# A change to a kernel

A Trainium2 kernel in Tile for eight cores. Each change is traced through the code before it is run; then its result is given, and at the end why.

## The reference

~~~python
import numpy as np
import jax
import jax.numpy as jnp
def _softmax(x, axis=-1):
    return jax.nn.softmax(x, axis=axis)
def _gelu(x):
    return jax.nn.gelu(x, approximate=True)
def _silu(x):
    return jax.nn.silu(x)
def _sigmoid(x):
    return jax.nn.sigmoid(x)
def _layernorm(x, axis=-1, eps=1e-05):
    m = jnp.mean(x, axis=axis, keepdims=True)
    v = jnp.var(x, axis=axis, keepdims=True)
    return (x - m) / jnp.sqrt(v + eps)
def _scatter_add(tgt, idx, src, axis=0):
    return tgt.at[idx].add(src)
def _segment_sum(src, seg, n):
    return jax.ops.segment_sum(src, seg, n)
kernel_name = 'mk_seq_preln_d1_jaxref_r8_70b0e6'
def setup_float32(seed: int=0):
    np.random.seed(seed)
    _w = jnp.asarray
    def _L0_attn_setup():
        import jax, jax.numpy as jnp
        import numpy as np
        B, S, E = (2, 256, 256)
        H = 16
        D = E // H
        def _rope(x):
            s, d = (x.shape[1], x.shape[3])
            pos = jnp.arange(s, dtype=jnp.float32)[:, None]
            theta = jnp.repeat(-jnp.arange(0, d, 2, dtype=jnp.float32) / d, 2)
            theta = jnp.power(10000.0, theta)
            angles = pos * theta[None, :]
            cos = jnp.cos(angles)[None, :, None, :]
            sin = jnp.sin(angles)[None, :, None, :]
            x_shift = jnp.stack((-x[..., 1::2], x[..., ::2]), axis=-1).reshape(x.shape)
            return x * cos + x_shift * sin
        key = jax.random.key(0)
        ks = jax.random.split(key, 9)
        sc = 1.0 / np.sqrt(E)
        return {'x': jax.random.normal(ks[0], (B, S, E), jnp.float32), 'Wq': jax.random.normal(ks[1], (E, E), jnp.float32) * sc, 'bq': jax.random.normal(ks[2], (E,), jnp.float32) * 0.01, 'Wk': jax.random.normal(ks[3], (E, E), jnp.float32) * sc, 'bk': jax.random.normal(ks[4], (E,), jnp.float32) * 0.01, 'Wv': jax.random.normal(ks[5], (E, E), jnp.float32) * sc, 'bv': jax.random.normal(ks[6], (E,), jnp.float32) * 0.01, 'Wo': jax.random.normal(ks[7], (E, E), jnp.float32) * sc, 'bo': jax.random.normal(ks[8], (E,), jnp.float32) * 0.01}
    _L0_attn_in = _L0_attn_setup()
    def _L0_ffn_setup():
        import jax, jax.numpy as jnp
        import numpy as np
        B, S, H, I = (1, 64, 256, 768)
        def _quantized_matmul(x, w, scale):
            wq = w.astype(jnp.float8_e4m3fn).astype(x.dtype)
            y = jnp.einsum('bsi,io->bso', x, wq)
            return y * scale
        key = jax.random.key(0)
        ks = jax.random.split(key, 7)
        return {'x': jax.random.normal(ks[0], (B, S, H), dtype=jnp.float32), 'gate_w': jax.random.normal(ks[1], (H, I), dtype=jnp.float32) * 0.02, 'up_w': jax.random.normal(ks[2], (H, I), dtype=jnp.float32) * 0.02, 'down_w': jax.random.normal(ks[3], (I, H), dtype=jnp.float32) * 0.02, 'gate_scale': jax.random.uniform(ks[4], (I,), dtype=jnp.float32, minval=0.5, maxval=1.5), 'up_scale': jax.random.uniform(ks[5], (I,), dtype=jnp.float32, minval=0.5, maxval=1.5), 'down_scale': jax.random.uniform(ks[6], (H,), dtype=jnp.float32, minval=0.5, maxval=1.5)}
    _L0_ffn_in = _L0_ffn_setup()
    _d = {'L0_attn_x': _L0_attn_in['x'], 'L0_attn_Wq': _L0_attn_in['Wq'], 'L0_attn_bq': _L0_attn_in['bq'], 'L0_attn_Wk': _L0_attn_in['Wk'], 'L0_attn_bk': _L0_attn_in['bk'], 'L0_attn_Wv': _L0_attn_in['Wv'], 'L0_attn_bv': _L0_attn_in['bv'], 'L0_attn_Wo': _L0_attn_in['Wo'], 'L0_attn_bo': _L0_attn_in['bo'], 'L0_ffn_gate_w': _L0_ffn_in['gate_w'], 'L0_ffn_up_w': _L0_ffn_in['up_w'], 'L0_ffn_down_w': _L0_ffn_in['down_w'], 'L0_ffn_gate_scale': _L0_ffn_in['gate_scale'], 'L0_ffn_up_scale': _L0_ffn_in['up_scale'], 'L0_ffn_down_scale': _L0_ffn_in['down_scale']}
    _x0 = _d['L0_attn_x']
    _d['L0_attn_x'] = jax.random.normal(jax.random.fold_in(jax.random.key(0), 1), (1, 1024, 256), dtype=_x0.dtype)
    del _x0
    return _d
def reference_float32(L0_attn_x, L0_attn_Wq, L0_attn_bq, L0_attn_Wk, L0_attn_bk, L0_attn_Wv, L0_attn_bv, L0_attn_Wo, L0_attn_bo, L0_ffn_gate_w, L0_ffn_up_w, L0_ffn_down_w, L0_ffn_gate_scale, L0_ffn_up_scale, L0_ffn_down_scale):
    def _L0_attn_ref(x, Wq, bq, Wk, bk, Wv, bv, Wo, bo):
        import jax, jax.numpy as jnp
        import numpy as np
        B, S, E = (2, 256, 256)
        H = 16
        D = E // H
        def _rope(x):
            s, d = (x.shape[1], x.shape[3])
            pos = jnp.arange(s, dtype=jnp.float32)[:, None]
            theta = jnp.repeat(-jnp.arange(0, d, 2, dtype=jnp.float32) / d, 2)
            theta = jnp.power(10000.0, theta)
            angles = pos * theta[None, :]
            cos = jnp.cos(angles)[None, :, None, :]
            sin = jnp.sin(angles)[None, :, None, :]
            x_shift = jnp.stack((-x[..., 1::2], x[..., ::2]), axis=-1).reshape(x.shape)
            return x * cos + x_shift * sin
        b, s, e = x.shape
        xq = (jnp.einsum('bse,fe->bsf', x, Wq) + bq).reshape(b, s, H, D)
        xk = (jnp.einsum('bse,fe->bsf', x, Wk) + bk).reshape(b, s, H, D)
        xv = (jnp.einsum('bse,fe->bsf', x, Wv) + bv).reshape(b, s, H, D)
        xq = _rope(xq)
        xk = _rope(xk)
        scores = jnp.einsum('bqhd,bkhd->bhqk', xq, xk) / jnp.sqrt(jnp.float32(D))
        causal = jnp.triu(jnp.ones((s, s), bool), k=1)
        scores = jnp.where(causal[None, None], -jnp.inf, scores)
        attn = jax.nn.softmax(scores, axis=-1)
        out = jnp.einsum('bhqk,bkhd->bqhd', attn, xv).reshape(b, s, e)
        return jnp.einsum('bse,fe->bsf', out, Wo) + bo
    def _L0_ffn_ref(x, gate_w, up_w, down_w, gate_scale, up_scale, down_scale):
        import jax, jax.numpy as jnp
        import numpy as np
        B, S, H, I = (1, 64, 256, 768)
        def _quantized_matmul(x, w, scale):
            wq = w.astype(jnp.float8_e4m3fn).astype(x.dtype)
            y = jnp.einsum('bsi,io->bso', x, wq)
            return y * scale
        gate = jax.nn.silu(_quantized_matmul(x, gate_w, gate_scale))
        up = _quantized_matmul(x, up_w, up_scale)
        fuse = gate * up
        return _quantized_matmul(fuse, down_w, down_scale)
    x = L0_attn_x
    x = x + _L0_attn_ref(_layernorm(x, axis=-1), L0_attn_Wq, L0_attn_bq, L0_attn_Wk, L0_attn_bk, L0_attn_Wv, L0_attn_bv, L0_attn_Wo, L0_attn_bo)
    x = x + _L0_ffn_ref(_layernorm(x, axis=-1), L0_ffn_gate_w, L0_ffn_up_w, L0_ffn_down_w, L0_ffn_gate_scale, L0_ffn_up_scale, L0_ffn_down_scale)
    return x
_drawn_inputs = setup_float32
def setup_float32(seed=0):
    import zlib
    import numpy as np
    out = dict(_drawn_inputs(seed))
    spreads = {}
    factors = {'L0_attn_bq': 33.177,
     'L0_attn_bk': 31.291,
     'L0_attn_bv': 5.721,
     'L0_attn_bo': 5.959,
     'L0_ffn_gate_scale': 5.342,
     'L0_ffn_up_scale': 6.194,
     'L0_ffn_down_scale': 6.024}
    for name, (base, spread) in spreads.items():
        noise = np.random.default_rng([zlib.crc32(name.encode()), seed]).standard_normal(out[name].shape)
        drawn = base * np.exp(spread * noise) if base else spread * noise
        out[name] = jnp.asarray(drawn.astype(out[name].dtype))
    for name, factor in factors.items():
        out[name] = (out[name] * factor).astype(out[name].dtype)
    return out
def setup_inputs():
    return {k: jnp.asarray(v).astype(jnp.bfloat16) for k, v in setup_float32(0).items()}
def reference(**inputs):
    out = reference_float32(**{k: v.astype(jnp.float32) for k, v in inputs.items()})
    return jax.tree.map(lambda v: v.astype(jnp.bfloat16), out)
~~~

## The kernel

This version passes the check below.

~~~python
import numpy as np
import ml_dtypes
from contextlib import ExitStack
import concourse.bass as bass
from concourse import mybir
from concourse.libnrt import CoreAddress, get_dma_mask_from_physical, logical_to_physical_core_id
BF = mybir.dt.bfloat16
F32 = mybir.dt.float32
I16 = mybir.dt.int16
ALU = mybir.AluOpType
ACTF = mybir.ActivationFunctionType
NORM2_MAX = 240.0 ** 2
G8 = [list(range(8))]
ALL8 = ("core_a", "core_b", "hbm")
NH, E, FI = 16, 256, 768
def input_shard_spec():
    return {"L0_attn_x": (None, ALL8, None)}
def _const_tables():
    hm = np.zeros((128, 8, 128), np.float32)
    for p in range(128):
        hm[p, p // 16] = 1.0
    d = np.arange(128) % 16
    theta = np.power(10000.0, -(d // 2 * 2).astype(np.float64) / 16.0).astype(np.float32)
    sign = np.where(d % 2 == 0, -1.0, 1.0)
    slot = np.arange(128)
    per = []
    for r in range(8):
        mask = (slot[:, None] <= 8 * np.arange(16)[None, :] + r).astype(np.float64)
        ang = ((128 * r + slot)[None, :].astype(np.float32) * theta[:, None]).astype(np.float64)
        per.append(np.concatenate([np.cos(ang), np.sin(ang) * sign[:, None], mask], axis=1))
    b = lambda a: a.astype(ml_dtypes.bfloat16)
    cen = (np.eye(256) - 1.0 / 256).reshape(2, 128, 256).transpose(1, 0, 2).reshape(128, 512)
    shm = np.where(np.arange(1031)[None, :] - 7 <= 8 * slot[:, None], 0.0, -1e30)
    return b(shm), b(np.concatenate([hm.reshape(128, 1024), cen], axis=1)), b(np.concatenate(per, axis=0))
def kernel(tc, ins, outs):
    nc = tc.nc
    out = outs[0]
    shm_np, hm_np, tab_np = _const_tables()
    shm_d = nc.inline_tensor(shm_np, name="shifted_mask")
    hm_d = nc.inline_tensor(hm_np, name="head_tab")
    tab_d = nc.inline_tensor(tab_np, name="core_tab")
    V, S, P, G, SP = nc.vector, nc.scalar, nc.tensor, nc.gpsimd, nc.sync
    with ExitStack() as st:
        sb = st.enter_context(tc.sbuf_pool(name="sb", bufs=1))
        ps = st.enter_context(tc.psum_pool(name="ps", bufs=1))
        T = lambda shape, dt, name: sb.tile(shape, dt, name=name)
        B = lambda bank, shape, dt, name, off=0: ps.tile(shape, dt, name=name, offset=2048 * bank + off)
        st.enter_context(tc.manual_schedule())
        x_sb = T([128, E], BF, "x_sb"); xs = T([128, 2, E], BF, "xs"); xq_sb = T([128, 2, E], BF, "xq_sb"); bob = T([128, E], BF, "bob")
        tab = T([128, 272], BF, "tab"); ident = T([128, 128], BF, "ident"); hmc = T([128, 1536], BF, "hmc")
        hmx = hmc[:, 0:1024].rearrange("p (h q) -> p h q", h=8)
        cen = hmc[:, 1024:1536].rearrange("p (t e) -> p t e", t=2)
        wk = T([128, 2, E], BF, "wk"); wq = T([128, 2, E], BF, "wq")
        wv = T([128, 2, E], BF, "wv"); wo = T([128, 2, E], BF, "wo")
        brow = T([128, 3, E], BF, "brow"); brs = T([128, 2, E], BF, "brs"); scl = T([128, 384], BF, "scl"); uscol = T([128, 1], BF, "uscol"); usb = T([128, 1], F32, "usb")
        fw = T([128, 768], BF, "fw")
        wt = lambda n: ins[n][:, :].rearrange("(t p) e -> p t e", p=128)
        row = lambda n: ins[n][:].rearrange("(o f) -> o f", o=1)
        V.memset(brow[:], 0.0)
        SP.dma_start(out=x_sb[:], in_=ins["L0_attn_x"][0])
        SP.dma_start(out=bob[:], in_=row("L0_attn_bo").broadcast_to([128, E]))
        S.dma_start(out=wq[:], in_=wt("L0_attn_Wq"))
        S.dma_start(out=wk[:], in_=wt("L0_attn_Wk"))
        for i, b in enumerate(("bq", "bk", "bv")):
            G.dma_start(out=brow[0:1, i, :], in_=row("L0_attn_" + b))
        pid = SP.partition_id()
        S.dma_start(out=wv[:], in_=wt("L0_attn_Wv"))
        SP.dma_start(out=tab[:], in_=tab_d[bass.ds(pid * 128, 128), :])
        SP.dma_start(out=hmc[:], in_=hm_d[:, :])
        SP.dma_start(out=wo[:], in_=wt("L0_attn_Wo"))
        ti = SP.snap(pid * 3 // 4)
        SP.dma_start(out=fw[:, 0:256].rearrange("p (k c) -> p k c", k=2), in_=wt("L0_ffn_gate_w").rearrange("p k (t c) -> t p k c", t=6)[bass.ds(ti, 1)].rearrange("o p k c -> (o p) k c"))
        SP.dma_start(out=fw[:, 256:512].rearrange("p (k c) -> p k c", k=2), in_=wt("L0_ffn_up_w").rearrange("p k (t c) -> t p k c", t=6)[bass.ds(ti, 1)].rearrange("o p k c -> (o p) k c"))
        SP.dma_start(out=fw[:, 512:768], in_=ins["L0_ffn_down_w"][bass.ds(ti * 128, 128), :])
        SP.dma_start(out=scl[:, 0:128], in_=row("L0_ffn_gate_scale")[:, bass.ds(ti * 128, 128)].broadcast_to([128, 128]))
        SP.dma_start(out=uscol[:], in_=ins["L0_ffn_up_scale"][bass.ds(ti * 128, 128)].rearrange("(f o) -> f o", o=1))
        SP.dma_start(out=scl[:, 128:384], in_=row("L0_ffn_down_scale").broadcast_to([128, E]))
        mask = tab[:, 256:272]
        negm = T([128, 1024], BF, "negm")
        dz = T([128, 512], BF, "dz"); V.memset(dz[:], 0.0)
        mhalf = T([128, 1], F32, "mhalf"); V.memset(mhalf[:], -0.5)
        dum = T([128, 1], F32, "dum")
        S.activation(dum[:], mhalf[:], ACTF.Exp)
        onef = T([128, 128], BF, "onef"); V.memset(onef[:], 1.0)
        ones = onef[0:1, :]
        G.affine_select(out=ident[:], in_=onef[:], compare_op=ALU.is_equal, fill=0.0, base=0, pattern=[[-1, 128]], channel_multiplier=1)
        vp = T([128, NH, 17], BF, "vp")
        V.memset(vp[:, :, 16:17], 1.0)
        Pt = [T([128, 8, 128], BF, "P%d" % R) for R in range(8)]
        V.memset(Pt[4][:, :, 0:64], 0.0)
        V.memset(brs[:], 0.0)
        for R in (1, 2, 3):
            V.memset(Pt[R][:, :, 0:16 * R], 0.0)
        dmy = B(7, [128, 512], F32, "dmy")
        def spin(n, w=512, d=None):
            for _ in range(n):
                P.matmul((d or dmy)[:, 0:w], lhsT=dz[:, 0:128], rhs=dz[:, 0:w], start=True, stop=True)
        def ln_stats(src, nm):
            stt = T([128, 6], F32, nm + "s"); mv = T([128, 2], F32, nm + "mv")
            ve = T([128, 1], F32, nm + "ve"); rs = T([128, 1], F32, nm + "rs")
            V.bn_stats(stt[:], src)
            V.bn_aggr(mv[:], stt[:])
            V.tensor_scalar(ve[:], mv[:, 1:2], 1e-5, None, ALU.add)
            G.tensor_tensor(rs[:], ve[:], mhalf[:], ALU.pow)
            return mv, rs
        def ln_apply(dst, src, st_):
            V.tensor_scalar(dst, src, st_[0][:, 0:1], st_[1][:], ALU.subtract, ALU.mult)
        swp = lambda ap: ap.rearrange("p (i s) -> p i s", s=2)[:, :, ::-1]
        def w_transpose(p, w, t):
            for k in range(2):
                P.transpose(p[:, k, :], w[:, t, k * 128:(k + 1) * 128], ident[:])
        def bias_mm(p, bi, half):
            for s in range(2):
                P.matmul(p[:, s, :], lhsT=(brs if s else brow)[:, bi, half * 128:half * 128 + 128], rhs=onef[:], start=(s == 0), stop=False, skip_group_check=True)
        def proj(p, wT, half):
            for s in range(2):
                for k in range(2):
                    P.matmul(p[:, s, :], lhsT=wT[half][s][:, k, :], rhs=xnT[:, k, :], start=False, stop=(k == 1), skip_group_check=True)
        kg = [T([128, 8, 128], BF, "kg%d" % i) for i in range(2)]
        qg = [T([128, 128], BF, "qg%d" % i) for i in range(2)]
        vg = T([128, 8, NH * 17], BF, "vg")
        gug = T([128, 8, 512], BF, "gug"); o1g = T([128, 8, 256], BF, "o1g"); dng = T([128, 8, E], BF, "dng")
        ng = T([128, 8, 32], BF, "ng")
        ccm = tc.collective(replica_groups=G8, shared_outs=[xq_sb[:], kg[0][0:64], kg[0][64:128], qg[0][:], qg[1][:], kg[1][:], vg[:], ng[:], gug[:], o1g[:], dng[:]], sems=9)
        cc = ccm.__enter__()
        sems = cc.sems
        arriving = {}
        def bcast(i, dst, src, **kw):
            inc, dsts = arriving.get(i, (0, []))
            arriving[i] = (inc + cc.remote_dma_broadcast_einops(dst, src, remote_sem=sems[i], **kw), dsts + [dst])
        def acquire(i):
            cc.wait_inc(sems[i], arriving[i][0], acquire=arriving[i][1])
        wTs = {n: [[T([128, 2, 128], BF, "%sT%d%d" % (n, t, s)) for s in range(2)] for t in range(2)] for n in ("wq", "wk")}
        def evac_half(n, t, p):
            S.copy(wTs[n][t][0][:], p[:])
            S.copy(wTs[n][t][1][:].rearrange("p k (i s) -> p k i s", s=2), p[:].rearrange("p k (i s) -> p k i s", s=2)[:, :, :, ::-1])
        spin(5)
        stk = ln_stats(x_sb[:], "lnk")
        xn = T([128, E], BF, "xn"); xnT = T([128, 2, 128], BF, "xnT")
        for R in (7, 6):
            G.memset(Pt[R][:, :, 0:16 * R], 0.0)
        ln_apply(xn[:], x_sb[:], stk)
        V.tensor_copy(brs[0:1].rearrange("p k (i s) -> p (k i) s", s=2), swp(brow[0:1, 0:2, :].rearrange("p k f -> p (k f)")))
        pwT = [B(i, [128, 2, 128], BF, "pw%d" % i) for i in range(4)]
        wl = (("wq", 0, wq), ("wk", 0, wk), ("wq", 1, wq), ("wk", 1, wk))
        def w_prep(i):
            n, t, w = wl[i]
            w_transpose(pwT[i], w, t)
            evac_half(n, t, pwT[i])
        w_prep(0)
        spin(1, 256)
        w_prep(1)
        w_prep(2)
        pq = [B(4, [128, 2, 128], F32, "pq0"), B(0, [128, 2, 128], F32, "pq1")]
        pk = [B(5, [128, 2, 128], F32, "pk0"), B(1, [128, 2, 128], F32, "pk1")]
        xp = B(6, [128, 2, 128], BF, "xp")
        for k in range(2):
            P.transpose(xp[:, k, :], xn[:, k * 128:(k + 1) * 128], ident[:])
        sxb = T([128, 1], F32, "sxb"); mxb = T([128, 1], F32, "mxb")
        V.scalar_tensor_tensor(xs[:, 0, :], x_sb[:], 1.0, bob[:], ALU.mult, ALU.add, accum_out=sxb[:])
        V.tensor_copy(xnT[:], xp[:])
        V.tensor_scalar(mxb[:], sxb[:], 1.0 / E, None, ALU.mult)
        V.tensor_scalar(xs[:, 1, :], xs[:, 0, :], mxb[:], None, ALU.subtract)
        bcast(0, xq_sb[:].rearrange("p t e -> p (t e)"), xs[:].rearrange("p t e -> p (t e)"), rearrange="R (c S) f -> S (R c) f", sizes={"c": 16, "S": 8})
        fe = T([128, 768], BF, "fe"); fq = T([128, 768], BF, "fq")
        w_prep(3)
        bias_mm(pq[0], 0, 0)
        bias_mm(pk[0], 1, 0)
        kT = [T([128, 128], BF, "kT%d" % i) for i in range(2)]
        qs = [T([128, 8, 16], BF, "qs%d" % i) for i in range(2)]
        t_ = {}
        def rmul(p, nm):
            t_[nm] = T([128, 2, 128], BF, "r" + nm)
            V.tensor_tensor(t_[nm][:], p[:], tab[:, 0:256].rearrange("p (s q) -> p s q", s=2), ALU.mult)
        def radd(dst, nm):
            r = (lambda ap: ap.rearrange("p (c s) -> p c s", s=8)) if nm[0] == "q" else (lambda ap: ap)
            V.tensor_tensor(dst, r(t_[nm][:, 0, :]), r(t_[nm][:, 1, :]), ALU.add)
        A2A = dict(rearrange="R p (S c) -> S p (R c)", sizes={"S": 8, "c": 16})
        qbd = [[T([128, 4, 128], BF, "qbd%d%d" % (i, g)) for g in range(2)] for i in range(2)]
        def expand(half):
            for hg in range(2):
                V.tensor_tensor(qbd[half][hg][:], qg[half][:].unsqueeze(1).broadcast_to([128, 4, 128]), hmx[:, 4 * hg:4 * hg + 4, :], ALU.mult)
        proj(pq[0], wTs["wq"], 0)
        rmul(pq[0], "q0")
        proj(pk[0], wTs["wk"], 0)
        rmul(pk[0], "k0")
        radd(qs[0][:].rearrange("p s c -> p c s"), "q0")
        radd(kT[0][:], "k0")
        bcast(1, qg[0][:], qs[0][:].rearrange("p s c -> p (s c)"), **A2A)
        for i, rows in enumerate((slice(0, 64), slice(64, 128))):
            bcast(2 + i, kg[0][rows], kT[0][rows, :], repeat="R p f -> S p R f")
        wvT = T([128, 2, E], BF, "wvT"); woT = T([128, 2, E], BF, "woT"); woc = T([128, 2, E], BF, "woc")
        pwv = B(6, [128, 2, 2, 128], BF, "pwv")
        for t in range(2):
            w_transpose(pwv[:, t], wv, t)
        S.copy(wvT[:].rearrange("p k (t f) -> p t k f", t=2), pwv[:])
        bias_mm(pq[1], 0, 1)
        bias_mm(pk[1], 1, 1)
        proj(pq[1], wTs["wq"], 1)
        rmul(pq[1], "q1")
        proj(pk[1], wTs["wk"], 1)
        rmul(pk[1], "k1")
        acquire(1)
        expand(0)
        pwo = B(2, [128, 2, 2, 128], BF, "pwo"); pwc = B(6, [128, 2, E], F32, "pwc")
        for t in range(2):
            w_transpose(pwo[:, t], wo, t)
        S.copy(woT[:].rearrange("p k (t f) -> p t k f", t=2), pwo[:])
        pv = B(7, [128, E], F32, "pv")
        P.matmul(pv[:], lhsT=onef[:], rhs=brow[:, 2, :], start=True, stop=False)
        for k in range(2):
            P.matmul(pv[:], lhsT=xnT[:, k, :], rhs=wvT[:, k, :], start=False, stop=(k == 1))
        for k in range(2):
            for t in range(2):
                P.matmul(pwc[:, k, :], lhsT=wo[:, t, k * 128:(k + 1) * 128], rhs=cen[:, t, :], start=(t == 0), stop=(t == 1))
        S.copy(vp[:, :, 0:16], pv[:].rearrange("p (h d) -> p h d", d=16))
        S.copy(woc[:], pwc[:])
        G.memset(Pt[5][:, :, 0:80], 0.0)
        bcast(0, vg[:], vp[:].rearrange("p h d -> p (h d)"), repeat="R p f -> S p R f")
        radd(qs[1][:].rearrange("p s c -> p c s"), "q1")
        radd(kT[1][:], "k1")
        bcast(7, qg[1][:], qs[1][:].rearrange("p s c -> p (s c)"), **A2A)
        bcast(4, kg[1][:], kT[1][:], repeat="R p f -> S p R f")
        nrm = T([128, 32], BF, "nrm"); sq = [T([128, 128], BF, "sq%d" % i) for i in range(4)]
        for i, v in enumerate((kT[0][:], kT[1][:], qs[0][:].rearrange("p s c -> p (s c)"), qs[1][:].rearrange("p s c -> p (s c)"))):
            G.tensor_tensor(sq[i][:], v, v, ALU.mult)
        V.tensor_scalar(fe[:].bitcast(I16), fw[:].bitcast(I16), 0x7F80, None, ALU.bitwise_and)
        V.tensor_scalar(fe[:], fe[:], 2.0 ** -6, 24.0, ALU.max, ALU.mult)
        G.tensor_copy(usb[:], uscol[:])
        xbc = xq_sb[:, 1, :]
        def x_bo(p):
            P.matmul(p, lhsT=ident[:], rhs=xq_sb[:, 0, :], start=True, stop=True)
        po = [B(6, [128, 8, 17], F32, "po0"), None]
        def po_zero(half):
            P.matmul(po[half][:].rearrange("p h d -> p (h d)"), lhsT=dz[:, 0:128], rhs=dz[:, 0:136], start=True, stop=True)
        f2 = lambda t: t[:, 0:256].rearrange("p (k c) -> p k c", k=2)
        round_ops = [
            lambda: V.tensor_tensor(fw[:], fw[:], fe[:], ALU.add),
            lambda: (G.tensor_tensor(fw[:, 0:256], fw[:, 0:256], fe[:, 0:256], ALU.subtract),
                     G.tensor_tensor(fq[:, 256:512], fw[:, 256:512], fe[:, 256:512], ALU.subtract),
                     G.tensor_tensor(fw[:, 512:768], fw[:, 512:768], fe[:, 512:768], ALU.subtract)),
            lambda: V.tensor_tensor(f2(fq), f2(fw), scl[:, 0:128].unsqueeze(1).broadcast_to([128, 2, 128]), ALU.mult),
            lambda: V.scalar_tensor_tensor(fq[:, 512:768], fw[:, 512:768], usb[:], scl[:, 128:384], ALU.mult, ALU.mult),
        ]
        chunks = [(0, c) for c in ((4,), (0,), (1, 7), (2, 6), (3, 5))] + [(1, c) for c in ((0,), (1, 7), (2, 6), (3, 5), (4,))]
        SLB = (4, 2, 0)
        wocT = T([128, 2, 128], BF, "wocT"); o1w = T([128, 256], BF, "o1w")
        def woc_transposed():
            pt = B(7, [128, 2, 128], F32, "pwocT")
            for k in range(2):
                for t in range(2):
                    P.matmul(pt[:, k, :], lhsT=cen[:, t, k * 128:(k + 1) * 128], rhs=wo[:, t, 128:256], start=(t == 0), stop=(t == 1))
            V.tensor_copy(wocT[:], pt[:])
        def o1_weights():
            pt = B(7, [128, 256], F32, "po1w")
            for u in range(2):
                for k in range(2):
                    P.matmul(pt[:, u * 128:u * 128 + 128], lhsT=wocT[:, k, :], rhs=fq[:, u * 256 + k * 128:u * 256 + (k + 1) * 128], start=(k == 0), stop=(k == 1))
            V.tensor_copy(o1w[:], pt[:])
        sviews = {}
        def smm(c):
            half, Rs = chunks[c]
            one = Rs == (4,)
            Sp = B(SLB[c % 3], [128, 2, 256 if one else 512], F32, "S%d" % c)
            off = 0
            views = []
            for R in Rs:
                w = 128 - 16 * R
                for hg in range(2):
                    P.matmul(Sp[:, hg, off:off + 4 * w].rearrange("p (h q) -> p h q", h=4), lhsT=kg[half][:, R, :],
                             rhs=qbd[half][hg][:, :, 16 * R:], start=c != 9 or hg == 0, stop=True, skip_group_check=c == 9)
                for hg in range(2 if c == 9 else 0):
                    P.matmul(Sp[:, hg, off:off + 4 * w].rearrange("p (h q) -> p h q", h=4)[:, :, 0:16], lhsT=ident[:], rhs=mneg[:], start=False, stop=True, skip_group_check=True)
                views.append((R, Sp[:, :, off:off + 4 * w].rearrange("p g (h q) -> p g h q", h=4)))
                off += 4 * w
            sviews[c] = views
        def smm_split(c, hg):
            R, rows = chunks[c][1][0], slice(0, 128 if hg else 64)
            w = 128 - 16 * R
            Sp = B(SLB[c] + hg, [128, 4, w], F32, "S%d%d" % (c, hg))
            P.matmul(Sp[:], lhsT=kg[0][rows, R, :], rhs=qbd[0][hg][rows, :, 16 * R:], start=True, stop=True)
            sviews[c, hg] = Sp
        def exps_split(c, hg):
            R = chunks[c][1][0]
            S.activation(Pt[R][:, 4 * hg:4 * hg + 4, 16 * R:], sviews[c, hg][:], ACTF.Exp, scale=0.25)
        def exps(c):
            for R, v in sviews[c]:
                S.activation(Pt[R][:, :, 16 * R:].rearrange("p (g h) q -> p g h q", g=2), v, ACTF.Exp, scale=0.25)
        def masks(c):
            for R in chunks[c][1]:
                dg = Pt[R][:, :, 16 * R:16 * R + 16]
                V.tensor_tensor(dg, dg, mask.unsqueeze(1).broadcast_to([128, 8, 16]), ALU.mult)
        def scores(c):
            smm(c); exps(c); masks(c)
        def pvs(c):
            half, Rs = chunks[c]
            for R in Rs:
                for h in range(8):
                    P.matmul(po[half][:, h, :], lhsT=Pt[R][:, h, :], rhs=vg[:, R, (half * 8 + h) * 17:(half * 8 + h + 1) * 17],
                             start=False, stop=True, skip_group_check=True)
        oT = T([128, 2, 128], BF, "oT")
        def safe_attention():
            sm = T([128, 1024], F32, "sm"); pb = T([128, 1024], BF, "pb"); pbT = T([128, 8, 128], BF, "pbT")
            rm = T([128, 1], F32, "rm"); nb = T([128, 1], F32, "nb")
            for half in range(2):
                pof = pgb[3][:, 0:136].rearrange("p (h d) -> p h d", h=8)
                P.matmul(pgb[3][:, 0:136], lhsT=dz[:, 0:128], rhs=dz[:, 0:136], start=True, stop=True)
                for h in range(8):
                    for b in range(2):
                        P.matmul(pgb[1 + b][:], lhsT=qbd[half][h // 4][:, h % 4, :],
                                 rhs=kg[half][:, 4 * b:4 * b + 4, :].rearrange("p r k -> p (r k)"), start=True, stop=True)
                    for b in range(2):
                        V.tensor_tensor(sm[:, 512 * b:512 * b + 512], pgb[1 + b][:], negm[:, 512 * b:512 * b + 512], ALU.add)
                    V.tensor_reduce(rm[:], sm[:], mybir.AxisListType.X, ALU.max)
                    V.tensor_scalar(nb[:], rm[:], -0.25, None, ALU.mult)
                    S.activation(pb[:], sm[:], ACTF.Exp, bias=nb[:], scale=0.25)
                    ptf = pgb[0][:].bitcast(BF).rearrange("p (r k) -> p r k", r=8)
                    for R in range(8):
                        P.transpose(ptf[:, R, :], pb[:, 128 * R:128 * R + 128], ident[:])
                    V.tensor_copy(pbT[:], ptf)
                    for R in range(8):
                        P.matmul(pof[:, h, :], lhsT=pbT[:, R, :], rhs=vg[:, R, (half * 8 + h) * 17:(half * 8 + h + 1) * 17],
                                 start=False, stop=True, skip_group_check=True)
                rd = T([128, 8], F32, "rdf%d" % half); on = T([128, 8, 16], BF, "onf%d" % half)
                V.reciprocal(rd[:], pof[:, :, 16])
                V.tensor_tensor(on[:], pof[:, :, 0:16], rd[:].unsqueeze(2).broadcast_to([128, 8, 16]), ALU.mult)
                opf = pgb[0][:, 0:64].bitcast(BF)
                P.transpose(opf, on[:].rearrange("p h d -> p (h d)"), ident[:])
                V.tensor_copy(oT[:, half, :], opf)
            for i in (None, 0, 1):
                if i != 1:
                    x1c(i)
                x1cc(i)
                x1(0, i)
                x1(1, i)
            h_copy()
            for g in range(4):
                gu_base(g)
                gu_o1(g)
            stats()
        def normalise(half):
            rd = T([128, 8], F32, "rd%d" % half); on = T([128, 8, 16], BF, "on%d" % half)
            V.reciprocal(rd[:], po[half][:, :, 16])
            V.tensor_tensor(on[:], po[half][:, :, 0:16], rd[:].unsqueeze(2).broadcast_to([128, 8, 16]), ALU.mult)
            return on
        def o_transpose(half, on):
            P.transpose(op[half], on[:].rearrange("p h d -> p (h d)"), ident[:])
            V.tensor_copy(oT[:, half, :], op[half])
        mneg = T([128, 4, 16], BF, "mneg")
        acquire(2)
        smm_split(0, 0)
        smm_split(1, 0)
        exps_split(0, 0)
        exps_split(1, 0)
        acquire(3)
        smm_split(0, 1)
        smm_split(1, 1)
        exps_split(0, 1)
        exps_split(1, 1)
        po_zero(0)
        smm(2)
        woc_transposed()
        masks(0)
        round_ops[0]()
        masks(1)
        round_ops[1]()
        smm(3)
        exps(2)
        pn = B(7, [128, 32], F32, "pn")
        for i in range(4):
            P.matmul(pn[:, 8 * i:8 * i + 8], lhsT=sq[i][:], rhs=hmx[:, :, 0], start=True, stop=True)
        V.tensor_copy(nrm[:], pn[:])
        bcast(5, ng[:], nrm[:], repeat="R p f -> S p R f")
        acquire(7)
        expand(1)
        V.memset(negm[0:1, 0:1], 0.0)
        SP.dma_start(out=negm[:], in_=shm_d[:, bass.ds(7 - pid, 1024)])
        acquire(0)
        pvs(0)
        smm(4)
        exps(3)
        masks(2)
        round_ops[2]()
        bcast(6, gug[:], fq[:, 0:512], repeat="R p f -> S p R f")
        pvs(1)
        acquire(4)
        smm(5)
        exps(4)
        o1_weights()
        bcast(6, o1g[:], o1w[:], repeat="R p f -> S p R f")
        pvs(2)
        smm(6)
        exps(5)
        masks(3)
        acquire(5)
        nm = T([128, 32], BF, "nm"); nmx = T([16, 2], F32, "nmx"); okf = T([16, 1], BF, "okf"); thr = T([16, 1], F32, "thr")
        flag = T([1, 1], mybir.dt.int32, "flag")
        V.memset(thr[:], NORM2_MAX)
        G.tensor_scalar(mneg[:], mask.unsqueeze(1).broadcast_to([128, 4, 16]), 1.0, 1e30, ALU.subtract, ALU.mult)
        V.tensor_reduce(nm[:], ng[:].rearrange("p r c -> p c r"), mybir.AxisListType.X, ALU.max)
        round_ops[3]()
        bcast(8, dng[:], fq[:, 512:768], repeat="R p f -> S p R f")
        exps(6)
        ptn = B(7, [16, 2, 128], BF, "ptn")
        for i in range(2):
            P.transpose(ptn[:, i, :], nm[:, 16 * i:16 * i + 16], ident[:])
        masks(4)
        V.tensor_reduce(nmx[:], ptn[:], mybir.AxisListType.X, ALU.max)
        V.scalar_tensor_tensor(okf[:], nmx[:, 0:1], nmx[:, 1:2], thr[:], ALU.mult, ALU.is_le)
        masks(5)
        masks(6)
        pvs(3)
        smm(7)
        exps(7)
        pvs(4)
        pfl = B(7, [1, 1], F32, "pfl")
        P.matmul(pfl[:], lhsT=okf[:], rhs=onef[0:16, 0:1], start=True, stop=True)
        V.tensor_copy(flag[:], pfl[:])
        on0 = normalise(0)
        smm(8)
        exps(8)
        smm(9)
        po[1] = B(7, [128, 8, 17], F32, "po1")
        po_zero(1)
        t6 = B(6, [128, 512], F32, "t6")
        op = [t6[:, 256:320].bitcast(BF), t6[:, 320:384].bitcast(BF)]
        pvs(5)
        pvs(6)
        masks(7)
        o_transpose(0, on0)
        acquire(6)
        acquire(8)
        ccm.__exit__(None, None, None)
        yg = T([128, 8, E], BF, "yg")
        cc2 = st.enter_context(tc.collective(replica_groups=G8, shared_outs=[yg[:]], sems=3))
        exps(9)
        pcc = B(3, [128, 512], F32, "pcc")
        pc = B(5, [128, 2, 128], F32, "pc")
        pw = [t6[:, 0:128], None]
        def x1c(half):
            for k in range(2):
                cols = slice(k * 128, k * 128 + 128)
                if half is None:
                    P.matmul(pc[:, k, :], lhsT=xq_sb[:, 1, cols], rhs=ident[:], start=k == 0, stop=True, skip_group_check=True)
                else:
                    P.matmul(pc[:, k, :], lhsT=woc[:, half, cols], rhs=oT[:, half, :], start=False, stop=True, skip_group_check=True)
        def x1cc(half):
            if half is None:
                P.matmul(pcc[:, 0:256], lhsT=ident[:], rhs=xq_sb[:, 1, :], start=True, stop=True, skip_group_check=True)
            else:
                P.matmul(pcc[:, 0:256], lhsT=oT[:, half, :], rhs=woc[:, half, :], start=False, stop=True, skip_group_check=True)
        def x1(c, half):
            cols = slice(c * 128, c * 128 + 128)
            if half is None:
                P.matmul(pw[c], lhsT=ident[:], rhs=xq_sb[:, 0, cols], start=True, stop=True, skip_group_check=True)
            else:
                P.matmul(pw[c], lhsT=oT[:, half, :], rhs=woT[:, half, cols], start=False, stop=True, skip_group_check=True)
        hT = T([128, 2, 128], BF, "hT")
        slots = (slice(0, 1), slice(2, 4), slice(4, 7, 2), slice(7, 8))
        width = (1, 2, 2, 1)
        tbank = (2, 0, 1, 4)
        pgb = [B(bank, [128, 512], F32, "pgu%d" % g) for g, bank in enumerate(tbank)]
        pgu = [pgb[g][:, 0:256 * n].rearrange("p (u n c) -> p u n c", u=2, n=n) for g, n in enumerate(width)]
        sq2 = T([128, 257], BF, "sq2"); ve2 = T([128, 1], F32, "ve2"); rs2 = T([128, 1], F32, "rs2")
        def h_copy():
            for k in range(2):
                V.tensor_copy(hT[:, k, :], pc[:, k, :])
        def gu_base(g):
            for k in range(2):
                for u in range(2):
                    P.matmul(pgu[g][:, u], lhsT=hT[:, k, :], rhs=gug[:, slots[g], u * 256 + k * 128:u * 256 + (k + 1) * 128], start=(k == 0 and u == 0), stop=True, skip_group_check=True)
        def gu_o1(g):
            for u in range(2):
                P.matmul(pgu[g][:, u], lhsT=oT[:, 1, :], rhs=o1g[:, slots[g], u * 128:u * 128 + 128], start=False, stop=True, skip_group_check=True)
        def stats():
            S.activation(sq2[:], pcc[:, 0:257], ACTF.Square, scale=1.0 / 16, accum_out=ve2[:])
            G.tensor_tensor(rs2[:], ve2[:], mhalf[:], ALU.pow)
        V.memset(pcc[:, 256:257], (256 * 1e-5) ** 0.5)
        x1c(None)
        pvs(7)
        masks(8)
        x1c(0)
        pvs(8)
        h_copy()
        pvs(9)
        on1 = normalise(1)
        S.activation(dum[:], mhalf[:], ACTF.Silu)
        gu_base(0)
        gu_base(1)
        o_transpose(1, on1)
        x1cc(None)
        x1cc(0)
        gu_base(3)
        x1cc(1)
        stats()
        gu_o1(0)
        gu_o1(1)
        gu_base(2)
        gu_o1(2)
        gu_o1(3)
        pw[1] = B(7, [128, 128], F32, "pwb")[:]
        for c in range(2):
            for i in (None, 0, 1):
                x1(c, i)
        fl = nc.values_load(flag[:], engines=[mybir.EngineType.PE, mybir.EngineType.Activation, mybir.EngineType.DVE, mybir.EngineType.Pool], min_val=0, max_val=16)
        y = T([128, E], BF, "y")
        def ffn(x):
            sgs, pfs = [], []
            for g, n in enumerate(width):
                sg = T([128, n, 128], F32, "sg%d" % g + x); f = T([128, n, 128], BF, "f%d" % g + x)
                S.activation(sg[:], pgu[g][:, 0], ACTF.Silu, scale=rs2[:])
                V.scalar_tensor_tensor(f[:], pgu[g][:, 1], rs2[:], sg[:], ALU.mult, ALU.mult)
                sgs.append(f)
            def f_transpose(g):
                n = width[g]
                pf = pgb[g][:, 0:64 * n].bitcast(BF).rearrange("p (n c) -> p n c", n=n); fT = T([128, n, 128], BF, "fT%d" % g + x)
                for t in range(n):
                    P.transpose(pf[:, t, :], sgs[g][:, t, :], ident[:])
                (S.copy if g < 3 else V.tensor_copy)(fT[:], pf)
                pfs.append(fT)
            def down(g):
                wd = dng[:, slots[g], :]
                for t in range(width[g]):
                    for c in range(2):
                        P.matmul(pw[c], lhsT=pfs[g][:, t, :], rhs=wd[:, t, 128 * c:128 + 128 * c], start=False, stop=True, skip_group_check=True)
            f_transpose(0)
            f_transpose(1)
            f_transpose(2)
            down(0)
            f_transpose(3)
            down(1)
            down(2)
            down(3)
            V.tensor_copy(y[:, 0:128], pw[0])
            S.copy(y[:, 128:256], pw[1])
        with tc.If(fl < 16, preferred_fallthrough_block=False) as cmp:
            safe_attention()
            ffn("s")
        with cmp.Else():
            ffn("f")
        cut = (0, 48, 96, 128)
        eng = mybir.EngineType
        for arm in tc.SwitchCoreId([eng.Pool, eng.SP], n=512):
            rank = arm.logical % 8
            phys = [logical_to_physical_core_id(arm.logical - rank + r, arm.node_id_4) for r in range(8)]
            if rank:
                to = CoreAddress.from_physical(phys[0])
                for a in range(3):
                    rows = slice(cut[a], cut[a + 1])
                    cc2.remote_dma(yg[rows, rank, :], y[rows, :], remote_sem=cc2.sems[a], pid=to.pnc, routing_id=to.rid,
                                   dma_engine_mask=get_dma_mask_from_physical(phys[rank], phys[0]))
            else:
                cc2.wait_entry_barrier(synchronizes=[yg[:]])
                own = out[0].rearrange("(j r) e -> j r e", r=8)
                SP.dma_start(out=own[:, 0, :], in_=y[:])
                n = sum(get_dma_mask_from_physical(p, phys[0]).bit_count() for p in phys[1:])
                for a in range(3):
                    rows = slice(cut[a], cut[a + 1])
                    cc2.wait_inc(cc2.sems[a], n, acquire=[yg[rows]])
                    SP.dma_start(out=own[rows, 1:8, :], in_=yg[rows, 1:8, :])
~~~

## The check

Each version is built for the chip and then run in the instruction-level simulator with its race detector on. The run must end, and the outputs must be finite and agree with the reference within bounds. A version can fail by a data race, a semaphore race, a deadlock, NaN or inf, wrong values, a read of memory that it has not written, or a refusal by the build. The simulator fills memory that was never written with NaN and refuses most reads of bytes that still belong to an earlier tile. Tile gives a tile its slot at its first write; tiles of one tag take their slots in the order in which the code first writes them, while other ready work may be reordered; a deadlock over slots is found when the kernel is built.

## Change 1, to the kernel above

~~~diff
--- before.py
+++ after.py
@@ -331,13 +331,15 @@
                 if i != 1:
                     x1c(i)
                 x1cc(i)
-                x1(0, i)
-                x1(1, i)
+                x1(i)
             h_copy()
             for g in range(4):
                 gu_base(g)
                 gu_o1(g)
+            for g in range(3):
+                u_copy(g)
             stats()
+            x1_scaled()
         def normalise(half):
             rd = T([128, 8], F32, "rd%d" % half); on = T([128, 8, 16], BF, "on%d" % half)
             V.reciprocal(rd[:], po[half][:, :, 16])
@@ -359,13 +361,16 @@
         exps_split(1, 1)
         po_zero(0)
         smm(2)
-        woc_transposed()
+        exps(2)
         masks(0)
         round_ops[0]()
+        round_ops[1]()
+        woc_transposed()
+        smm(3)
+        exps(3)
         masks(1)
-        round_ops[1]()
-        smm(3)
-        exps(2)
+        smm(4)
+        exps(4)
         pn = B(7, [128, 32], F32, "pn")
         for i in range(4):
             P.matmul(pn[:, 8 * i:8 * i + 8], lhsT=sq[i][:], rhs=hmx[:, :, 0], start=True, stop=True)
@@ -373,61 +378,56 @@
         bcast(5, ng[:], nrm[:], repeat="R p f -> S p R f")
         acquire(7)
         expand(1)
-        V.memset(negm[0:1, 0:1], 0.0)
-        SP.dma_start(out=negm[:], in_=shm_d[:, bass.ds(7 - pid, 1024)])
-        acquire(0)
-        pvs(0)
-        smm(4)
-        exps(3)
         masks(2)
         round_ops[2]()
         bcast(6, gug[:], fq[:, 0:512], repeat="R p f -> S p R f")
-        pvs(1)
+        acquire(0)
+        pvs(0)
         acquire(4)
         smm(5)
-        exps(4)
+        pvs(1)
+        exps(5)
+        smm(6)
+        pvs(2)
+        exps(6)
+        masks(3)
         o1_weights()
         bcast(6, o1g[:], o1w[:], repeat="R p f -> S p R f")
-        pvs(2)
-        smm(6)
-        exps(5)
-        masks(3)
         acquire(5)
         nm = T([128, 32], BF, "nm"); nmx = T([16, 2], F32, "nmx"); okf = T([16, 1], BF, "okf"); thr = T([16, 1], F32, "thr")
         flag = T([1, 1], mybir.dt.int32, "flag")
         V.memset(thr[:], NORM2_MAX)
         G.tensor_scalar(mneg[:], mask.unsqueeze(1).broadcast_to([128, 4, 16]), 1.0, 1e30, ALU.subtract, ALU.mult)
         V.tensor_reduce(nm[:], ng[:].rearrange("p r c -> p c r"), mybir.AxisListType.X, ALU.max)
+        masks(4)
         round_ops[3]()
         bcast(8, dng[:], fq[:, 512:768], repeat="R p f -> S p R f")
-        exps(6)
+        smm(7)
+        pvs(3)
+        exps(7)
         ptn = B(7, [16, 2, 128], BF, "ptn")
         for i in range(2):
             P.transpose(ptn[:, i, :], nm[:, 16 * i:16 * i + 16], ident[:])
-        masks(4)
         V.tensor_reduce(nmx[:], ptn[:], mybir.AxisListType.X, ALU.max)
         V.scalar_tensor_tensor(okf[:], nmx[:, 0:1], nmx[:, 1:2], thr[:], ALU.mult, ALU.is_le)
-        masks(5)
-        masks(6)
-        pvs(3)
-        smm(7)
-        exps(7)
         pvs(4)
+        smm(8)
+        exps(8)
         pfl = B(7, [1, 1], F32, "pfl")
         P.matmul(pfl[:], lhsT=okf[:], rhs=onef[0:16, 0:1], start=True, stop=True)
+        masks(5)
         V.tensor_copy(flag[:], pfl[:])
         on0 = normalise(0)
-        smm(8)
-        exps(8)
         smm(9)
+        masks(6)
         po[1] = B(7, [128, 8, 17], F32, "po1")
         po_zero(1)
         t6 = B(6, [128, 512], F32, "t6")
         op = [t6[:, 256:320].bitcast(BF), t6[:, 320:384].bitcast(BF)]
         pvs(5)
+        o_transpose(0, on0)
         pvs(6)
         masks(7)
-        o_transpose(0, on0)
         acquire(6)
         acquire(8)
         ccm.__exit__(None, None, None)
@@ -435,7 +435,8 @@
         cc2 = st.enter_context(tc.collective(replica_groups=G8, shared_outs=[yg[:]], sems=3))
         exps(9)
         pcc = B(3, [128, 512], F32, "pcc")
-        pc = B(5, [128, 2, 128], F32, "pc")
+        b5 = B(5, [128, 512], F32, "b5")
+        pc = b5[:, 0:256].rearrange("p (k c) -> p k c", k=2)
         pw = [t6[:, 0:128], None]
         def x1c(half):
             for k in range(2):
@@ -449,22 +450,27 @@
                 P.matmul(pcc[:, 0:256], lhsT=ident[:], rhs=xq_sb[:, 1, :], start=True, stop=True, skip_group_check=True)
             else:
                 P.matmul(pcc[:, 0:256], lhsT=oT[:, half, :], rhs=woc[:, half, :], start=False, stop=True, skip_group_check=True)
-        def x1(c, half):
-            cols = slice(c * 128, c * 128 + 128)
-            if half is None:
-                P.matmul(pw[c], lhsT=ident[:], rhs=xq_sb[:, 0, cols], start=True, stop=True, skip_group_check=True)
-            else:
-                P.matmul(pw[c], lhsT=oT[:, half, :], rhs=woT[:, half, cols], start=False, stop=True, skip_group_check=True)
+        def x1(half):
+            lhsT, rhs = (ident[:], xq_sb[:, 0, :]) if half is None else (oT[:, half, :], woT[:, half, :])
+            P.matmul(b5[:, 256:512], lhsT=lhsT, rhs=rhs, start=False, stop=True, skip_group_check=True)
         hT = T([128, 2, 128], BF, "hT")
-        slots = (slice(0, 1), slice(2, 4), slice(4, 7, 2), slice(7, 8))
-        width = (1, 2, 2, 1)
+        slots = (slice(0, 3, 2), slice(3, 5), slice(6, 7), slice(7, 8))
+        width = (2, 2, 1, 1)
         tbank = (2, 0, 1, 4)
         pgb = [B(bank, [128, 512], F32, "pgu%d" % g) for g, bank in enumerate(tbank)]
         pgu = [pgb[g][:, 0:256 * n].rearrange("p (u n c) -> p u n c", u=2, n=n) for g, n in enumerate(width)]
         sq2 = T([128, 257], BF, "sq2"); ve2 = T([128, 1], F32, "ve2"); rs2 = T([128, 1], F32, "rs2")
+        us = [T([128, n, 128], BF, "us%d" % g) for g, n in enumerate(width)]
+        xd = T([128, E], BF, "xd")
+        def u_copy(g):
+            V.tensor_copy(us[g][:], pgu[g][:, 1])
+        def x1_scaled():
+            V.tensor_scalar(xd[:], b5[:, 256:512], rs2[:], ve2[:], ALU.mult, ALU.mult)
+        def y_start():
+            for c in range(2):
+                P.matmul(pw[c], lhsT=ident[:], rhs=xd[:, 128 * c:128 * c + 128], start=True, stop=True, skip_group_check=True)
         def h_copy():
-            for k in range(2):
-                V.tensor_copy(hT[:, k, :], pc[:, k, :])
+            V.tensor_copy(hT[:], pc)
         def gu_base(g):
             for k in range(2):
                 for u in range(2):
@@ -477,52 +483,63 @@
             G.tensor_tensor(rs2[:], ve2[:], mhalf[:], ALU.pow)
         V.memset(pcc[:, 256:257], (256 * 1e-5) ** 0.5)
         x1c(None)
+        x1c(0)
+        h_copy()
         pvs(7)
         masks(8)
-        x1c(0)
+        V.memset(negm[0:1, 0:1], 0.0)
+        SP.dma_start(out=negm[:], in_=shm_d[:, bass.ds(7 - pid, 1024)])
+        gu_base(0)
         pvs(8)
-        h_copy()
         pvs(9)
         on1 = normalise(1)
         S.activation(dum[:], mhalf[:], ACTF.Silu)
-        gu_base(0)
         gu_base(1)
+        x1cc(None)
         o_transpose(1, on1)
-        x1cc(None)
         x1cc(0)
-        gu_base(3)
+        gu_base(2)
         x1cc(1)
         stats()
         gu_o1(0)
+        u_copy(0)
         gu_o1(1)
-        gu_base(2)
+        u_copy(1)
         gu_o1(2)
+        u_copy(2)
+        for i in (None, 0, 1):
+            x1(i)
+        x1_scaled()
+        gu_base(3)
         gu_o1(3)
         pw[1] = B(7, [128, 128], F32, "pwb")[:]
-        for c in range(2):
-            for i in (None, 0, 1):
-                x1(c, i)
         fl = nc.values_load(flag[:], engines=[mybir.EngineType.PE, mybir.EngineType.Activation, mybir.EngineType.DVE, mybir.EngineType.Pool], min_val=0, max_val=16)
         y = T([128, E], BF, "y")
         def ffn(x):
             sgs, pfs = [], []
-            for g, n in enumerate(width):
-                sg = T([128, n, 128], F32, "sg%d" % g + x); f = T([128, n, 128], BF, "f%d" % g + x)
+            def act(g):
+                sg = T([128, width[g], 128], BF, "sg%d" % g + x); f = T([128, width[g], 128], BF, "f%d" % g + x)
                 S.activation(sg[:], pgu[g][:, 0], ACTF.Silu, scale=rs2[:])
-                V.scalar_tensor_tensor(f[:], pgu[g][:, 1], rs2[:], sg[:], ALU.mult, ALU.mult)
+                V.tensor_tensor(f[:], us[g][:], sg[:], ALU.mult)
                 sgs.append(f)
             def f_transpose(g):
                 n = width[g]
                 pf = pgb[g][:, 0:64 * n].bitcast(BF).rearrange("p (n c) -> p n c", n=n); fT = T([128, n, 128], BF, "fT%d" % g + x)
                 for t in range(n):
                     P.transpose(pf[:, t, :], sgs[g][:, t, :], ident[:])
-                (S.copy if g < 3 else V.tensor_copy)(fT[:], pf)
+                (V.tensor_copy if g % 2 else S.copy)(fT[:], pf)
                 pfs.append(fT)
             def down(g):
                 wd = dng[:, slots[g], :]
                 for t in range(width[g]):
                     for c in range(2):
                         P.matmul(pw[c], lhsT=pfs[g][:, t, :], rhs=wd[:, t, 128 * c:128 + 128 * c], start=False, stop=True, skip_group_check=True)
+            y_start()
+            act(0)
+            u_copy(3)
+            act(1)
+            act(2)
+            act(3)
             f_transpose(0)
             f_transpose(1)
             f_transpose(2)
@@ -531,8 +548,8 @@
             down(1)
             down(2)
             down(3)
-            V.tensor_copy(y[:, 0:128], pw[0])
-            S.copy(y[:, 128:256], pw[1])
+            V.tensor_scalar(y[:, 0:128], pw[0], rs2[:], None, ALU.mult)
+            S.activation(y[:, 128:256], pw[1], ACTF.Copy, scale=rs2[:])
         with tc.If(fl < 16, preferred_fallthrough_block=False) as cmp:
             safe_attention()
             ffn("s")
~~~

### Trace

1. Hunks in order.
   - `safe_attention` uses `x1(i)` and adds `u_copy(g)` for g = 0..2 and `x1_scaled()`.
   - Smm, exps, masks, pvs, round ops, `woc_transposed` and acquires are reordered. This touches S tiles in banks 0-5, `Pt`, bank 7 and sems 0, 4-6, 8.
   - `o_transpose(0)` moves up.
   - `pc` becomes columns 0:256 of the whole-bank tile `b5`, and `x1` accumulates in columns 256:512.
   - `slots`, `width`: 0,2 / 3,4 / 6 / 7 with (2,2,1,1).
   - New `us`, `xd`, `y_start`; `h_copy` is one copy.
   - The `negm` load moves after `masks(8)`.
   - `ffn` multiplies unscaled u by silu and scales by `rs2` at the end.

2. S banks under the new order, with `SLB = (4, 2, 0)`. Chunks 0,3,6,9 use banks 4-5, chunks 1,4,7 use 2-3, and chunks 2,5,8 use 0-1. Is each tile read before its successor is written? `smm(3)` follows `exps_split(0,1)`; `smm(4)` follows `exps_split(1,1)`. `smm(5)` follows `exps(2)`, `smm(6)` follows `exps(3)`, `smm(7)` follows `exps(4)`, `smm(8)` follows `exps(5)`, `smm(9)` follows `exps(6)`. Every reader is traced first, so Tile has the edge.

3. `Pt[R]` is shared by both halves. Does a second-half exp overwrite probabilities not yet consumed?
   - R=0: `masks(1)`, `pvs(1)`, then `exps(5)`.
   - R=1,7: `masks(2)`, `pvs(2)`, then `exps(6)`.
   - R=2,6: `masks(3)`, `pvs(3)`, then `exps(7)`.
   - R=3,5: `masks(4)`, `pvs(4)`, then `exps(8)`.
   - R=4: `masks(0)`, `pvs(0)`, then `exps(9)`.

   For the second half, `masks(5)` and `masks(6)` precede `pvs(5)`; `masks(7)` follows `exps(7)` and precedes `pvs(7)`; `masks(8)` precedes `pvs(8)`. Chunk 9 is masked through `mneg`, which G writes before `smm(9)`. No mask is missed or doubled.

4. Acquires. `smm(3)` and `smm(4)` read `kg[0]` and `qbd[0]`, covered by acquires 2, 3 and 1. `pvs(0)`, the first `vg` reader, follows `acquire(0)`. `smm(5)` reads `kg[1]` and `qbd[1]` after `acquire(4)`, and after `expand(1)`, which follows `acquire(7)`. The sends for 0, 4 and 7 are issued earlier on every core, and bcast 5 precedes `acquire(5)`. Both bcasts on sem 6 and the one on 8 precede their acquires. No core waits on a send that lies behind its own wait.

5. Bank 7 runs `pwocT`, `pn`, `po1w`, `ptn`, `pfl`, `po1`, `pwb`. Each has its V read before the next write: `wocT`, `nrm`, `o1w`, `nmx`, `flag`, then `normalise(1)`. `o1_weights` needs `fq[0:512]`, made by `round_ops[1]` and `[2]`, both earlier; `wocT` is earlier as well.

6. Bank 6: `normalise(0)` reads `po[0]` before `o_transpose(0, on0)` writes `t6`. `op` is defined before that call. `x1c(0)` reads `oT[:, 0, :]` after it, so the earlier `h_copy` has its inputs.

7. `b5` accumulates with `start=False` in columns 256:512; what clears the bits? `x1c(None)` k=0 has `start=k == 0`. The Trainium skill's PSUM page says such a matmul clears the bits of the whole 2 KiB bank for the quadrants it writes, here all four. Nothing else writes 256:512, so `x1(None)` overwrites and halves 0 and 1 add. In the safe arm `x1c(None)` clears again before `x1(None)`. S6 held bank 5 last and was read by `exps(6)`; S9 is 2×256 fp32, bank 4 only.

8. Slots. `ti = pid * 3 // 4` gives 0,0,1,2,3,3,4,5 for cores 0..7. The new slots 0,2,3,4,6,7 give tiles 0,1,2,3,4,5, each once. Width 2 fills 512 fp32 columns, exactly one bank. `pgu[0]` on bank 2 follows `exps(7)`; `pgu[1]` and `pgu[2]` on banks 0 and 1 follow `exps(8)`; `pgu[3]` on bank 4 follows `exps(9)`.

9. Algebra. Formerly y = x1 + Σ(u·rs2·silu(g·rs2))·wd. Now pw = xd + Σ(u·silu)·wd and y = rs2·pw, so xd must be x1/rs2. `x1_scaled` forms x1·rs2·ve2 with rs2 = ve2^-0.5, which is x1·sqrt(ve2). That matches. `xd`, `us` and `sg` add bf16 roundings of about 2^-9 relative, like those already in `f` and the output.

10. Writers of new names. `us[0..2]` are written before the If and again in the safe arm after the new gate/up sums. `us[3]` is written in `ffn` by `u_copy(3)`, before `act(3)` reads it. `xd` is written after `stats()` in both paths.

11. Could V's `u_copy(g)` and S's `act(g)` meet in one bank? They read disjoint halves of one bank, and the vector operation no longer depends on `sg` at that point. The PSUM page counts read against read as a collision. However, both are accesses within the single tile `pgb[g]`, and Tile serialises same-bank pairs of two engines within a tensor. `u_copy(3)` in bank 4 gets an edge to `act(3)` the same way. Then `f_transpose(g)` reads `f`, which depends on both.

12. `pwb` is now first written inside the arms, by `y_start`. Is bank 7 free there? `normalise(1)` read `po1`, and PE already consumed `on1` in `o_transpose(1, on1)`; `xd` comes later still on V. `start=True` clears banks 6 and 7, so `down` accumulates onto `xd`. Tile `y` is likewise first written in the arms, although it displaces nothing. How the builder moves PSUM ownership inside an arm is not in the printed lines.

13. Operand rules. `tensor_scalar` with `rs2` and `ve2` uses two fp32 pointers, the same dtype, and one PSUM input. `tensor_tensor` for `f` has two SBUF inputs starting at partition 0. `S.activation(..., ACTF.Copy, scale=rs2[:])` uses a per-partition scale; the ScalarE page allows pointer scales, and Copy appears in every table set. G touches no PSUM.

14. `negm`: the memset and the SP load still precede the If. The largest slice runs to 7+1024 = 1031, the table's width. The only reader is the safe arm, whose V add depends on the DMA through the tile.

15. Growth is about 2 KiB per partition (`us` 1536 B, `xd` 512 B), and `sg` halves. No space concern.

16. Weighing: no step left a fault open. The riskiest new access is the `u_copy`/`act` pair in one bank, closed by both naming the one tile `pgb[g]`; next is `pwb`'s first write inside the arms, closed by `o_transpose(1, on1)`. The change is forecast to pass.

Verdict before the run: it passes the check (chance of passing: 81 in 100).

### Result

The version passed the check.

## Why change 1 passed

A near version gave wrong values:

~~~text
AssertionError: relative error 1.752473e-01 > 2e-2
assert 0.17524726870900673 < 0.02
~~~

From that version to this one:

~~~diff
--- before.py
+++ after.py
@@ -386,9 +386,9 @@
         acquire(4)
         smm(5)
+        pvs(1)
         exps(5)
-        pvs(1)
         smm(6)
+        pvs(2)
         exps(6)
-        pvs(2)
         masks(3)
         o1_weights()
@@ -404,9 +404,9 @@
         bcast(8, dng[:], fq[:, 512:768], repeat="R p f -> S p R f")
         smm(7)
+        pvs(3)
         exps(7)
         ptn = B(7, [16, 2, 128], BF, "ptn")
         for i in range(2):
             P.transpose(ptn[:, i, :], nm[:, 16 * i:16 * i + 16], ident[:])
-        pvs(3)
         V.tensor_reduce(nmx[:], ptn[:], mybir.AxisListType.X, ALU.max)
         V.scalar_tensor_tensor(okf[:], nmx[:, 0:1], nmx[:, 1:2], thr[:], ALU.mult, ALU.is_le)
~~~

Each `Pt[R]` holds first-half probabilities and later second-half ones. `exps(5)` writes `Pt[0]`, `exps(6)` writes `Pt[1]` and `Pt[7]`, `exps(7)` writes `Pt[2]` and `Pt[6]`. The change hoists these exps, so the easiest break was an exp overwriting what `pvs` had not yet used. In the passing version `pvs(1)`, `pvs(2)` and `pvs(3)` stand just before `exps(5)`, `exps(6)` and `exps(7)`.

The near version has each pair the other way round. `pvs(1)` then multiplies the first half's `vg` columns by the second half's exponentials for R=0. `pvs(2)` and `pvs(3)` do the same for R=1, 7, 2 and 6. Those diagonals are also unmasked, since `masks(5)`, `masks(6)` and `masks(7)` come later. Only R=4, 3 and 5 stay right, so `po[0]` and `on0` are finite but wrong, which fits the relative error of 0.175.

The deciding rule comes from the language: Tile derives dependencies from the order in which the code accesses a tile. It ordered the near version's reads after the exps, so no race was there to report. In the starting kernel `pvs(1)`, `pvs(2)` and `pvs(3)` also preceded those exps.

The trace in hindsight. The forecast was right. Step 3 decided it: it paired every first-half `pvs` with the exp that reuses its `Pt[R]`. All five pairs recount correctly: R=0; 1,7; 2,6; 3,5; 4. The near version breaks exactly three of them.

One detail is false, without effect on the verdict: step 2 gives chunk 9 banks 4-5, but its tile is 2×256 fp32 and fills bank 4 only, as step 7 says.

Step 12 left open how the builder treats PSUM ownership of `pwb` first written inside the arms; the pass settles that the build accepts it. Step 11's shared-bank reads by `u_copy` and `act` raised no report in the simulator; on a chip this is not run, and it rests on Tile serialising same-bank pairs within one tensor. Step 16 ranked that pair as riskiest, whereas the near version shows the `pvs`/`exps` order was the narrow place.

To carry over. When a reordering hoists writes into a tile that is reused for a second pass, list for each tile the last first-pass read and the first second-pass write in code order. Tile will faithfully order a read placed too late, giving wrong values without a race.
